# A change to a kernel

A Trainium2 kernel in raw Bass. Each change is traced through the code before it is run; then its result is given, and at the end why.

## The inputs

The reference program's inputs, by name, type and shape:

~~~text
x: float32 [4, 512, 128]
ctx_1024: float32 [4, 32, 128]
L0_attn_gate_w: float32 [128, 1, 7]
L0_attn_gate_b: float32 [128]
L0_attn_cand_w: float32 [128, 1, 7]
L0_attn_cand_b: float32 [128]
L0_attn_log_decay: float32 [128]
L0_attn_out_w: float32 [128, 128]
L0_attn_out_b: float32 [128]
L0_attn_norm_w: float32 [128]
L0_xattn_ln1_g: float32 [128]
L0_xattn_ln1_b: float32 [128]
L0_xattn_ln2_g: float32 [128]
L0_xattn_ln2_b: float32 [128]
L0_xattn_Wq: float32 [128, 1024]
L0_xattn_Wkv: float32 [128, 2048]
L0_xattn_Wo: float32 [1024, 128]
L0_ffn_Wq: float32 [128, 128]
L0_ffn_bq: float32 [128]
L0_ffn_Wk: float32 [128, 128]
L0_ffn_bk: float32 [128]
L0_ffn_Wv: float32 [128, 128]
L0_ffn_bv: float32 [128]
L0_ffn_Wo: float32 [128, 128]
L0_ffn_bo: float32 [128]
L0_ffn_router_w: float32 [128, 1]
L0_ffn_router_b: float32 [1]
L0_ffn_W1: float32 [4, 128, 512]
L0_ffn_b1: float32 [4, 512]
L0_ffn_W2: float32 [4, 512, 128]
L0_ffn_b2: float32 [4, 128]
L0_ffn_ln1_g: float32 [128]
L0_ffn_ln1_b: float32 [128]
L0_ffn_ln2_g: float32 [128]
L0_ffn_ln2_b: float32 [128]
L1_attn_norm1_w: float32 [128]
L1_attn_norm2_w: float32 [128]
L1_attn_conv_w: float32 [128, 4]
L1_attn_conv_b: float32 [128]
L1_attn_wq: float32 [128, 128]
L1_attn_wk: float32 [128, 128]
L1_attn_wv: float32 [128, 128]
L1_attn_wb: float32 [128, 16]
L1_attn_wa: float32 [128, 16]
L1_attn_wo: float32 [128, 128]
L1_attn_wg: float32 [128, 345]
L1_attn_wu: float32 [128, 345]
L1_attn_wd: float32 [345, 128]
L1_xattn_Wq: float32 [128, 128]
L1_xattn_bq: float32 [128]
L1_xattn_Wk: float32 [128, 128]
L1_xattn_bk: float32 [128]
L1_xattn_Wv: float32 [128, 128]
L1_xattn_bv: float32 [128]
L1_xattn_Wo: float32 [128, 128]
L1_xattn_bo: float32 [128]
L1_ffn_ln1_w: float32 [128]
L1_ffn_ln2_w: float32 [128]
L1_ffn_wqkv: float32 [192, 128]
L1_ffn_wo: float32 [128, 128]
L1_ffn_gate_w: float32 [8, 128]
L1_ffn_w13: float32 [8, 512, 128]
L1_ffn_w2: float32 [8, 128, 256]
~~~

## The kernel

This version passes the check below. Parts that the changes do not touch are left out, as marked.

~~~python
from contextlib import ExitStack
import numpy as np
import concourse.bass as bass
from concourse import mybir
ALU = mybir.AluOpType
ACT = mybir.ActivationFunctionType
AX = mybir.AxisListType
F32 = mybir.dt.float32
I32 = mybir.dt.int32
BF16 = mybir.dt.bfloat16
B, T, D = 4, 512, 128
H, HD = 16, 8
XH, XD = 16, 64
S = 32
KEYS = T + S
QB = T // 128
# ... lines 17 to 19 left out
FI, FC = 345, 3
# ... lines 21 to 29 left out
OUT_LAG = 8
# ... lines 31 to 57 left out
def program(nc, xT, ctxT, vecs, groups, out, stages=6):
    ctx = ExitStack()
    with ctx:
# ... lines 61 to 63 left out
        def sem(name):
            if name not in sem_of:
                sem_of[name] = ctx.enter_context(nc.semaphore(name))
            return sem_of[name]
        vec = sb("vec", NVEC)
        x_cur = sb("x_cur", B * T).rearrange("p (b t) -> p b t", b=B)
        x_aux = sb("x_aux", B * T).rearrange("p (b t) -> p b t", b=B)
        cent = sb("cent", B * T).rearrange("p (b t) -> p b t", b=B)
        dev = sb("dev", B * T).rearrange("p (b t) -> p b t", b=B)
# ... lines 73 to 82 left out
        wt = {}
# ... lines 84 to 91 left out
        ps = ctx.enter_context(nc.psum_tensor("ps", [128, 8, 512], F32))
        def v(name, i=0, n=1):
            c = VEC[name][0] + i
            return vec[:, c:c + n]
# ... lines 96 to 103 left out
        ident, ones = wt["ident"], wt["ones"]
# ... lines 105 to 124 left out
                e.matmul(ps[:, slot, 0:w], wt["centre"], src, start=True, stop=True).then_inc(sem("norm_mean"), 1)
# ... lines 126 to 179 left out
            def done(self, n):
                return sem("norm_done"), self.first + n + 1
        counts = {x: 0 for x in ("mean", "act", "sq")}
        def make_norm(*a, **k):
            n = Norm(*a, **k)
            N, A = len(n.chunks), len(n.on_act)
            n.first_mean, n.before = counts["mean"], n.first
            n.first_act, n.first_sq = counts["act"], counts["sq"]
            counts["mean"] += N if n.mean else 0
            counts["act"] += A
            counts["sq"] += N - A
            return n
# ... lines 192 to 223 left out
        def add_norms(*norms):
            items = [(n, b) for n in norms for b in range(len(n.chunks))]
            for n in norms[1:]:
                n.before = norms[0].first
            pe_steps.append(norm_pe(items))
            act_steps.append(norm_act(items))
            dve_steps.append(norm_dve(items))
        def batches(src, dst):
            return [(src[:, b, :], dst[:, b, :], T, b) for b in range(B)]
        def counted(name, base=0, step=1):
            return [(sem(name), base + step * (b + 1)) for b in range(B)]
        pe_steps, act_steps, dve_steps, pool_steps, sp_steps = [], [], [], [], []
        final = None
# ... lines 237 to 244 left out
        P = TAPS // 2
# ... lines 246 to 262 left out
        n_ctx = make_norm([(ctx_in[:, :], ctx_ln[:, :], B * S, 3)], [(sem("load_ctx"), 16)], gain="x_ln1_g",
                          bias="x_ln1_b", other_table=True)
# ... lines 265 to 336 left out
        if stages >= 2:
# ... lines 338 to 372 left out
            f_normed, f_squared, f_rooted = sem("f_normed"), sem("f_squared"), sem("f_rooted")
# ... lines 374 to 404 left out
            at7 = {u: n_ + 1 for n_, u in enumerate(uses7)}
            assert len(at7) == len(uses7) == 3 * XP + B + 8 * B
            qk_before = {u: n_ for n_, u in enumerate([u for u in uses7 if u[0] in ("q", "k", "m", "s", "fq", "fk")])}
# ... lines 408 to 416 left out
            def b2_pe(e):
                def free7(use):
                    if at7[use] > 1:
                        e.wait_ge(sem("bank7_read"), at7[use] - 1)
# ... lines 421 to 425 left out
                             start=True, stop=True).then_inc(sem("bank7_written"), 1)
                def early(use):
                    kind, b = use
                    free7(use)
                    if kind == "m":
                        e.wait_ge(sem("bank7_read"), at7["out", b])
# ... lines 432 to 439 left out
                    e.matmul(ps[:, 7, :], lhs, rhs, start=True, stop=True).then_inc(sem("bank7_written"), 1)
# ... lines 441 to 448 left out
                    e.wait_ge(sem("bank7_read"), at7["k", n])
# ... lines 450 to 578 left out
            def b2_act(e):
# ... lines 580 to 585 left out
                def exp(P, r):
# ... lines 587 to 589 left out
                    at_ = 2 * P % 4 + r
                    e.activation(prob_of(P, r).rearrange("p (a k) -> p a k", a=2), score_banks(r), ACT.Exp,
                                 bias=x_neg[:, at_:at_ + 1], accum_out=x_sums[:, at_:at_ + 1]).then_inc(sem("exp_done"), 1)
# ... lines 593 to 614 left out
                        f_root(e, early_at(i - 1)[1], sem("bank7_written"), qk_before[early_at(i - 1)] + 1,
                               sem("bank7_read"), at7[early_at(i - 1)])
# ... lines 617 to 622 left out
            def b2_dve(e):
# ... lines 624 to 631 left out
                def normalise(P):
                    at_ = 2 * P % 4
# ... lines 634 to 639 left out
                    e.wait_ge(sem("bank7_written"), qk_before["q", n] + 1)
                    if n >= 2:
                        e.wait_ge(sem("scored"), (n - 1) * 8)
                    e.tensor_scalar(x_qq[:, n % 2, :], ps[:, 7, :], 0.125, None, ALU.mult).then_inc(sem("bank7_read"), 1)
                def k_read(n):
                    e.wait_ge(sem("bank7_written"), qk_before["k", n] + 1)
                    for r in range(2):
                        i = e.tensor_copy(x_kt[64 * r:64 * r + 64, n % 2, MAIN[r]:MAIN[r] + T], ps[64 * r:64 * r + 64, 7, :])
                    i.then_inc(sem("bank7_read"), 1)
# ... lines 649 to 652 left out
                    e.tensor_copy(ot_of(g % 8), ps[:, 7, :]).then_inc(sem("bank7_read"), 1)
# ... lines 654 to 658 left out
                def total(b):
                    e.wait_ge(sem("b2_out"), b + 1)
                    e.tensor_tensor(x_aux[:, b, :], ps[:, 7, :], x_cur[:, b, :], ALU.add).then_inc(sem("bank7_read"), 1)
                def early_read(i):
                    if i % 4 == 3 and early_at(i - 2) and early_at(i - 2)[0] == "s":
                        f_scale(e, early_at(i - 2)[1])
                    for use in ([early_at(i - 1)] if i % 4 == 2 else [early_at(i)] if i % 4 == 3 else []):
                        if not use:
                            continue
                        kind, b = use
# ... lines 669 to 671 left out
                            f_square(e, b, sem("bank7_written"), count, sem("bank7_read"), at7[use])
                        elif kind == "fq":
                            e.wait_ge(sem("bank7_written"), count)
                            e.tensor_scalar(f_scr[:, 0, :], ps[:, 7, :], v("f_bq"), HD ** -0.5, ALU.add,
                                            ALU.mult).then_inc(sem("bank7_read"), 1)
                        elif kind == "fk":
                            e.wait_ge(sem("bank7_written"), count)
                            e.tensor_scalar(f_scr[:, 2, :], ps[:, 7, :], v("f_bk"), None,
                                            ALU.add).then_inc(sem("bank7_read"), 1)
# ... lines 681 to 712 left out
            def b2_pool(e):
                e.wait_ge(*b1_done)
                for n in range(XP):
# ... lines 716 to 719 left out
                    for r in range(2):
                        at_ = T * (1 - r)
# ... lines 722 to 733 left out
            f_written = {x: (sem("bank7_read"), at7[x, 0]) for x in ("fq", "fk")}
            b2_done = (sem("bank7_read"), at7["out", B - 1])
        def narrow(nth, src, src_ready, dst, tag, load, wq, wk, wv, wo, bias_v=None, rope=None, early=None, head=0, border=None):
# ... lines 737 to 747 left out
            if early is not None:
                at_ = lambda a, n: arena[:, a:a + n]
# ... lines 750 to 757 left out
            else:
                at_ = lambda a, n: arena[:, a:a + n]
# ... lines 760 to 793 left out
            EXTRA = {head + 1: ("v", 0, 0), head + 4: ("m", B - 1, 0), head + 8: ("s", B - 1, 0)} if early is not None else {}
# ... lines 795 to 814 left out
            at7 = {u: n_ + 1 for n_, u in enumerate(uses)}
# ... lines 816 to 822 left out
            def qk(e, b, j):
                if b and border is not None and b == 1:
# ... lines 825 to 827 left out
                    else:
                        e.wait_ge(b7_read, at7["qk", 0, NQ - 1])
                elif b:
                    e.wait_ge(*src_ready[b])
                    if border is not None and b == 2 and j == 0:
                        e.wait_ge(*border["bank7"])
                    if at7["qk", b, j] > 1:
                        e.wait_ge(b7_read, at7["qk", b, j] - 1)
                else:
                    e.wait_ge(*src_ready[0])
                    e.wait_ge(sem("b5_shift"), B * QB)
                    if j >= 2:
                        e.wait_ge(b7_read, at7["qk", b, j - 2])
                e.matmul(ps[:, bank_of(b, j), :], mats[j], src[:, b, :], start=True, stop=True).then_inc(written, 1)
            def score_step(e, step):
# ... lines 843 to 846 left out
                if border is not None and step == 0:
                    e.wait_ge(b7_read, at7["qk", 1, NQ - 1])
# ... lines 849 to 858 left out
            def turn_step(e, step):
                G, u = step // 16, step % 16
                if u == 5 and 1 <= G <= NG:
                    e.wait_ge(m_split, 4 * G)
                    if G == 1 and early is not None:
# ... lines 864 to 876 left out
            def border_value(e):
                e.wait_ge(*src_ready[0])
                e.wait_ge(sem("b5_heads"), B)
# ... lines 880 to 883 left out
            def pe(e):
                e.wait_ge(sem("load_" + load), 16)
                def pv(n_):
# ... lines 887 to 889 left out
                    if p == 0:
                        e.wait_ge(b7_read, at7["v", b, 0])
# ... lines 892 to 899 left out
                def out(b):
                    e.wait_ge(ot_done, batches_0 + b + 1)
                    e.wait_ge(b7_read, at7["out", b, 0] - 1)
                    e.matmul(ps[:, 7, :], wt[wo], ot, start=True, stop=True).then_inc(written, 1)
                for step in range(head, STEPS):
# ... lines 905 to 907 left out
                    extra = EXTRA.get(step)
                    if extra and extra[0] == "m":
                        e.wait_ge(*b2_done)
                        e.wait_ge(b7_read, at7[extra] - 1)
                        e.matmul(ps[:, 7, :], wt["centre"], x_aux[:, B - 1, :], start=True, stop=True).then_inc(written, 1)
                    if extra and extra[0] == "s":
# ... lines 914 to 921 stand in the diff
                        hg, h, k = G2 % 4, u % 4, u // 4
                        if u == 0:
                            e.wait_ge(m_rows, 16 * (G2 + 1))
# ... lines 925 to 928 left out
                        elif early is not None:
                            e.wait_ge(b7_read, at7["qk", 1, NQ - 1])
# ... lines 931 to 945 left out
                    if v_of(step) and v_of(step)[0] == "v":
                        b = v_of(step)[1]
                        if early is not None and b == 0:
                            e.wait_ge(*b2_done)
                        e.wait_ge(b7_read, at7["v", b, 0] - 1)
                        value(e, b, 7)
                    g, r = raw_group(step)
                    if r == 5 and g >= 0 and g % 4 == 3 and g < NG - 1:
                        out(g // 4)
                out(B - 1)
# ... lines 956 to 963 stand in the diff
                        e.wait_ge(m_turned, groups_0 + G)
                        if G >= 3:
                            e.wait_ge(m_rows, 16 * (G - 2))
# ... lines 967 to 974 left out
                    if 0 <= m < 16 * NG:
                        e.wait_ge(score2, m + 1)
                        if m >= 8:
# ... lines 978 to 985 stand in the diff
                        x, rest = scr_[:, 2 * w, :], scr_[:, 2 * w + 1, :]
                        if step == 0:
                            if early is not None and b == 0:
                                e.wait_ge(*f_written[("fq", "fk")[w]])
                            else:
                                e.wait_ge(qk_ready, ready_0 + 2 * b + w + 1)
                            if b:
                                e.wait_ge(parts_out, 16 * 8 * b)
                            i = e.tensor_copy(part[:, 0, :], x)
                        else:
                            e.wait_ge(s_, base + step)
                            if step == 1:
                                i = e.tensor_tensor(rest, x, part[:, 0, :], ALU.subtract)
                            elif step == 2:
                                i = e.tensor_copy(part[:, 1, :], rest)
                            else:
                                i = e.tensor_tensor(part[:, 2, :], rest, part[:, 1, :], ALU.subtract)
                        i.then_inc(s_, 1)
            def qk_read(e, b, j):
                to = scr_1 if b == 1 else dev
                e.wait_ge(written, at7["qk", b, j])
# ... lines 1007 to 1010 left out
                if rope:
# ... lines 1012 to 1014 left out
                    if j % 2:
                        e.wait_ge(b7_read, at7["qk", b, j])
                        e.tensor_tensor(to[:, j - 1, :], to[:, j - 1, :], to[:, j, :],
                                        ALU.add).then_inc(qk_ready, 1)
                else:
                    if j == 0:
                        i = e.tensor_scalar(to[:, 0, :], bank, v("f_bq"), SC, ALU.add, ALU.mult)
                    else:
                        i = e.tensor_scalar(to[:, 2, :], bank, v("f_bk"), None, ALU.add)
                    i.then_inc(b7_read, 1)
                    e.wait_ge(b7_read, at7["qk", b, j])
                    e.nop().then_inc(qk_ready, 1)
            def value_read(e, b, bank):
                e.wait_ge(written, at7["v", b, 0])
# ... lines 1029 to 1032 left out
                in_v = ps[:, bank, :].rearrange("p (k h d) -> p k h d", k=4, h=H)
                if bias_v:
                    bias = wt[bias_v].rearrange("p (h d) -> p h d", h=H).unsqueeze(1).to_broadcast([128, 4, H, HD])
                    e.tensor_tensor(out_v, in_v, bias, ALU.add).then_inc(b7_read, 1)
# ... lines 1037 to 1045 left out
            def dve(e):
                def total(b):
                    e.wait_ge(written, at7["out", b, 0])
                    if bias_v:
                        o = e.scalar_tensor_tensor(out=dst[:, b, :], in0=ps[:, 7, :], scalar=v("f_bo"),
                                                   in1=x_cur[:, b, :], op0=ALU.add, op1=ALU.add)
                    else:
                        o = e.tensor_tensor(dst[:, b, :], ps[:, 7, :], x_cur[:, b, :], ALU.add)
                    o.then_inc(b7_read, 1)
                def turn_back(b):
                    e.wait_ge(comb_done, groups_0 + 4 * (b + 1))
                    if b:
                        e.wait_ge(written, at7["out", b - 1, 0])
                    e.transpose(ot, comb.rearrange("p c r -> p (c r)")).then_inc(ot_done, 1)
                for step in range(head, STEPS):
                    G, u = step // 16, step % 16
                    use = EXTRA.get(step - 1, " ")
                    if use[0] == "m":
                        f_square(e, B - 1, written, at7[use], b7_read, at7[use])
                    if use[0] == "s":
# ... lines 1066 to 1073 stand in the diff
                            e.wait_ge(part_done, 4 * g + 4)
                            if g >= 2:
                                e.wait_ge(comb_done, groups_0 + g - 1)
                            e.transpose(turned[:, g % 2].rearrange("p c r -> p (c r)"),
# ... lines 1078 to 1085 left out
                        if r == 7 and g % 4 == 3 and g < NG - 1:
                            total(g // 4)
# ... lines 1088 to 1093 left out
                total(B - 1)
            def pool(e):
# ... lines 1096 to 1108 left out
                if early is None:
                    e.wait_ge(sem("b5_shift"), 1)
                else:
                    e.wait_ge(sem("ctx_turned"), XPAIRS - 2)
                    e.memset(ones_row, 1.0).then_inc(ones_set, 1)
                    split(e, 1, (0, 1))
# ... lines 1115 to 1120 left out
                def combine(g):
# ... lines 1122 to 1124 left out
                    e.tensor_tensor(comb[:, :, 8 * (g % 4):8 * (g % 4) + 8], turned[:, g % 2, :, 0:HD],
                                    rs.unsqueeze(2).to_broadcast([128, 16, HD]), ALU.mult).then_inc(comb_done, 1)
                if early is None:
                    e.wait_ge(sem("b5_sum"), B)
                    e.memset(ones_row, 1.0).then_inc(ones_set, 1)
                for G in range(NG + 3):
                    if (2 if early is not None else 1) <= G <= NG:
# ... lines 1132 to 1134 left out
                    if G % 4 < 2 and G // 4 + 1 < B and 16 * G >= head:
                        split(e, G // 4 + 1, (G % 4,))
            def pack(e, b, w, hg):
                heads = slice(4 * hg, 4 * hg + 4)
                for j in range(3):
                    r = 8 * j if w else 0
                    e.dma_start(packs[w][b % 2][hg][24 * j:24 * j + 24, :, :], scr[b, w, r:r + 24].rearrange(
                        "r (h t) -> r h t", h=H)[:, heads, :]).then_inc(packed[hg], 16)
            def sp(e):
                for b in range(B):
                    for i, ready in ((0, 1), (1, 3), (2, 4)):
                        for w in range(2):
                            e.wait_ge((split_q, split_k)[w], 4 * b + ready)
                            for r in ((i, i + 3) if w and i < 2 else (i,)):
                                e.dma_start(scr[b, w, 8 * r:8 * r + 8].rearrange("d (h t) -> (d h) t", h=H),
# ... lines 1150 to 1160 left out
                    if b == 0:
                        e.wait_ge(ones_set, nth + 1)
                        for a in range(2):
                            if a and early is not None:
                                e.wait_ge(sem("pv_done"), XP)
                            for hg in range(4):
                                e.dma_start(k_pack[a][hg][ROWS:ROWS + 3, :, :],
                                            ones_row.unsqueeze(1).to_broadcast([3, 4, T])).then_inc(ones_rows, 16)
# ... lines 1169 to 1183 left out
        if stages >= 3:
# ... lines 1185 to 1194 left out
            NI = E0 * C0
            def moe_pe(e):
                e.wait_ge(sem("load_wM0"), 16)
                def route(b):
                    e.wait_ge(*n3.done(b))
                    if b == 0:
                        e.wait_ge(*n3.done(3))
# ... lines 1202 to 1224 left out
            def moe_act(e):
                for n in range(B * NI):
# ... lines 1227 to 1229 left out
                    e.activation(act_r[:, n % 4, :], ps[:, n % 4, :], ACT.Relu,
                                 bias=v("f_b1", n % NI)).then_inc(sem("relu_done"), 1)
# ... lines 1232 to 1238 left out
            def moe_dve(e):
# ... lines 1240 to 1256 left out
                def total(b):
                    e.wait_ge(sem("moe_down"), (b + 1) * NI)
                    e.wait_ge(sem("masks"), b + 1)
                    link(e, e.tensor_tensor(x_aux[:, b, :], ps[:, 4 + b % 2, :], x_aux[:, b, :], ALU.add))
                    for ex in range(E0):
                        i = e.scalar_tensor_tensor(out=x_aux[:, b, :], in0=mask[:, b % 2, ex, :],
                                                   scalar=v("f_b2", ex), in1=x_aux[:, b, :], op0=ALU.mult, op1=ALU.add)
                        if ex < E0 - 1:
                            link(e, i)
                    i.then_inc(sem("b3_sum"), 1)
# ... lines 1267 to 1290 left out
        def gated(tag, per, rows, src, src_done, w_gate, w_up, w_down, act_r, weight=None, load=None, weight_ready=None,
                  extra=None):
            s_up, s_silu, s_prod, s_down = (sem(f"{tag}_{x}") for x in ("up", "silu", "prod", "down"))
            s_in = sem(tag + "_gated") if weight else s_prod
            extra = extra or {}
# ... lines 1296 to 1343 left out
                    extra["total"](e, b).then_inc(sem(tag + "_sum"), 1)
# ... lines 1345 to 1358 left out
        if stages >= 4:
# ... lines 1360 to 1476 left out
            def b4_act(e):
# ... lines 1478 to 1480 left out
                e.activation(split_i(g_alpha), tokens_by_i(ps[:, 0:B, :]), ACT.Sigmoid,
                             bias=v("four")).then_inc(sem("b4_act_read"), 1)
# ... lines 1483 to 1485 left out
                for n_, (sq, r, first) in enumerate(((k_sq, r_k, 2 * B), (q_sq, r_q, 4 * B))):
# ... lines 1487 to 1489 left out
                    for b in range(B):
                        x, done = r[:, b * T:b * T + T], n_ * B + b + 1
# ... lines 1492 to 1514 left out
                for n_ in range(NB - 1):
                    for a, js in enumerate(halves):
                        if n_:
                            e.wait_ge(state[a], n_)
                        e.activation(rank1[:, n_ % 2, js, :, BL], hist[:, n_, js, :], ACT.Copy,
                                     scale=gamma[:, n_:n_ + 1]).then_inc(carry[a], 1)
                    if n_ < PICKS - QK:
                        picked(QK + n_)
            def b4_dve(e):
# ... lines 1524 to 1534 left out
                a_, b_, g_, e_, z_ = (by_i(x) for x in (g_alpha, g_beta, g_gamma, g_to_end, g_z))
# ... lines 1536 to 1599 left out
                for n_ in range(NB):
# ... lines 1601 to 1613 left out
                    for a, js in enumerate(halves):
                        e.wait_ge(scan[a], 3 * n_ + 1)
                        e.tensor_reduce(neg_delta[:, n_, :, js], terms[:, slot, :, js, :], AX.X,
                                        ALU.add).then_inc(scan[a], 1)
                    if n_ < NB - 1:
# ... lines 1619 to 1625 left out
                        for a, js in enumerate(halves):
                            e.wait_ge(scan[a], 3 * n_ + 3)
                            e.wait_ge(carry[a], n_ + 1)
                            e.tensor_reduce(hist[:, n_ + 1, js, :], rank1[:, n_ % 2, js, :, :], AX.X,
                                            ALU.add).then_inc(state[a], 1)
# ... lines 1631 to 1635 left out
            for oc, (n0, size) in enumerate(OUT):
                at_ = n0 + size + (OUT_LAG if size == 32 else 4)
# ... lines 1638 to 1642 left out
            def output(e, oc, step):
                n0, size = OUT[oc]
                blks, t0, t1 = slice(n0, n0 + size), n0 * BL, (n0 + size) * BL
                if step == OUT_OPS:
                    e.wait_ge(sem("b4_mixed"), oc + 1)
                    e.tensor_tensor(x_aux[:, :, t0:t1], out_bank(oc)[:, :, 0:size * BL], x_cur[:, :, t0:t1],
                                    ALU.add).then_inc(sem("b4_h"), 1)
# ... lines 1650 to 1725 left out
            n = make_norm([(x_aux[:, b, :], hn[:, b, :], T, b) for b in range(B)], [(sem("b4_h"), len(OUT))] * B, gain="norm2_w",
                          eps="eps6", mean=False)
            add_norms(n)
            c = Carve()
            qc = c(B * T).rearrange("p (b t) -> p b t", b=B)
            pc = c(4 * T).rearrange("p (a h s) -> p a h s", a=4, h=H)
            kc = c(B * S).rearrange("p (b s) -> p b s", b=B)
            kblk = c(B * H * S).rearrange("p (b h s) -> p b h s", b=B, h=H)
# ... lines 1734 to 1736 left out
            inv5 = c(T)
            st5 = c(4 * H).rearrange("p (a h) -> p a h", a=4)
            bo5 = stat[:, 62:63]
            N5 = B * QB
            def b5_context_pe(e, b, i):
                if (b, i) == (0, 2):
                    e.wait_ge(sem("load_wE"), 16)
# ... lines 1744 to 1749 stand in the diff
                            i = e.matmul(ps[32 * r:32 * r + 32, 7, b_ * 128:b_ * 128 + 128], ctx_in[:, b_ * S:b_ * S + S],
                                         wt["c_Wv"], start=True, stop=True)
                    i.then_inc(sem("b5_proj"), 1)
            def b5_context_dve(e, b, i):
                if (b, i) == (1, 0):
# ... lines 1755 to 1797 stand in the diff
            def g_square(e, kind, b):
                if kind == "s":
                    e.wait_ge(bank7_r, r_0 + g_use("m", b))
                    if b:
                        e.wait_ge(*g_norms(b - 1)[1])
                else:
                    e.wait_ge(*g_norms(b)[0])
                e.activation(g_dev, g_cent if kind == "s" else x_cur[:, b, :], ACT.Square).then_inc(f_squared, 1)
            def g_root(e, kind, b):
                e.wait_ge(bank7_w, w_0 + g_use(kind, b))
                e.activation(g_dev, ps[:, 7, :], ACT.Ln, bias=v("eps5")).then_inc(bank7_r, 1)
                e.wait_ge(bank7_r, r_0 + g_use(kind, b))
                e.activation(g_dev, g_dev, ACT.Exp, scale=-0.5).then_inc(f_rooted, 1)
            def g_centred(e, b):
# ... lines 1812 to 1832 stand in the diff
                        for k in range(4):
                            i = e.matmul(ps[32 * k:32 * k + 32, bank, :], wt["v_mask"] if lhs is None else lhs[:, k, :],
# ... lines 1835 to 1850 stand in the diff
                            e.wait_ge(sem("b5_q"), b + 1)
                        if n_ >= 2:
                            e.wait_ge(sem("b5_shift"), n_ - 1)
                        e.matmul(ps[:, n_ % 2, :], qc[:, b, q * 128:q * 128 + 128], kblk[:, b, :, :], start=True,
                                 stop=True).then_inc(sem("b5_score"), 1)
                    if 2 <= n_ < N5 + 2:
                        m = n_ - 2
                        e.wait_ge(sem("b5_exp"), m + 1)
                        if m >= 2:
                            e.wait_ge(sem("b5_evac"), m - 1)
                        for k in range(4):
# ... lines 1862 to 1895 stand in the diff
                    if 2 <= n_ < N5 + 2:
                        m = n_ - 2
                        b, q = m // QB, m % QB
                        e.wait_ge(sem("b5_turn"), m + 1)
                        if b >= 2 and q == 0:
# ... lines 1901 to 1917 stand in the diff
                def total(b):
                    e.wait_ge(sem("b5_out"), b + 1)
# ... lines 1920 to 1926 stand in the diff
                        e.wait_ge(sem("b5_score"), n_ + 1)
                        link(e, e.tensor_reduce(st5[:, a, :], score, AX.X, ALU.max))
                        if n_ >= 4:
# ... lines 1930 to 1959 stand in the diff
            hn6 = c(B * T).rearrange("p (b t) -> p b t", b=B)
            n7 = make_norm(batches(x_aux, hn6), b6_res, gain="m_ln2_w", mean=False)
            add_norms(n7)
# ... lines 1963 to 1991 left out
            def r_exp(e, b):
                e.wait_ge(sem("r_shift"), b + 1)
                e.activation(r8[0], r8[0], ACT.Exp).then_inc(sem("r_exp"), 1)
# ... lines 1995 to 2000 left out
            def top2_a(e, b):
                pr = r8[0]
                lg = ps[:, 6, 0:QB * E1].rearrange("p (q e) -> p q e", q=QB)
                bc = lambda x: x.unsqueeze(2).to_broadcast([128, QB, E1])
# ... lines 2005 to 2007 left out
            def top2_b(e, b):
                pr, eq, sel1, p2, sel2, both = r8
                bc = lambda x: x.unsqueeze(2).to_broadcast([128, QB, E1])
                e.wait_ge(sem("r_exp"), b + 1)
                link(e, e.tensor_reduce(r1[1], pr, AX.X, ALU.add))
# ... lines 2013 to 2019 left out
                link(e, e.scalar_tensor_tensor(out=p2, in0=sel1, scalar=-2.0, in1=pr, op0=ALU.mult, op1=ALU.add))
# ... lines 2021 to 2025 left out
                link(e, e.tensor_tensor(r1[7], r1[3], r1[5], ALU.add))
                link(e, e.reciprocal(r1[7], r1[7]))
                link(e, e.tensor_tensor(both, sel1, sel2, ALU.add))
# ... lines 2029 to 2086 left out
            def w13_of(i, half):
                ex, k = i // C1, i % C1
                at_ = ex * 512 + half * 256 + k * 128
                return w13[:, at_:at_ + 128]
            gated("b6f", E1 * C1, 128, hn6, [n7.done(b) for b in range(B)], lambda i: w13_of(i, 0),
                  lambda i: w13_of(i, 1), lambda i: w2[:, i * 128:(i + 1) * 128], act6, load="wM1",
                  weight=lambda b, i: wide_w[:, b % 2, i // C1, :], weight_ready=lambda b: (sem("r_wide"), E1 * (b + 1)),
                  extra={"pe": pe_extra, "act": act_extra, "dve": dve_extra, "total": b6_total,
# ... lines 2095 to 2097 left out
            final = n
        def store(e):
            for b in range(B):
                e.wait_ge(*final.done(b))
                e.dma_start(out[:, b, :], x_cur[:, b, :]).then_inc(sem("stored"), 16)
# ... lines 2103 to 2227 left out
~~~

## The check

Each version is built for the chip and then run in the instruction-level simulator with its race detector on. The run must end, and the outputs must be finite and agree with the reference within bounds. A version can fail by a data race, a semaphore race, a deadlock, NaN or inf, wrong values, a read of memory that it has not written, or a refusal by the build. The simulator fills memory that was never written with NaN and refuses most reads of bytes that still belong to an earlier tile.

## Change 1, to the kernel above

~~~diff
--- before.py
+++ after.py
@@ -914,8 +914,8 @@
                         e.wait_ge(f_squared, B)
                         e.wait_ge(b7_read, at7[extra] - 1)
                         e.matmul(ps[:, 7, :], ones, f_dev, start=True, stop=True).then_inc(written, 1)
-                    if border is not None and step == 2:
-                        border["pe_last"](e)
+                    if border is not None:
+                        border["pe"](e, step)
                     m = step - LAG
                     if 0 <= m < 16 * NG:
                         G2 = m // 16
@@ -956,8 +956,8 @@
             def act(e):
                 for step in range(STEPS):
                     G, u = step // 16, step % 16
-                    if border is not None and step == 2:
-                        border["act_last"](e)
+                    if border is not None:
+                        border["act"](e, step)
                     if EXTRA.get(step, " ")[0] == "s":
                         f_root(e, B - 1, written, at7[EXTRA[step]], b7_read, at7[EXTRA[step]])
                     if u == 7 and 1 <= G <= NG:
@@ -978,8 +978,8 @@
                             e.wait_ge(part_done, (m - 8) // 4 + 1)
                         q0 = u // 4 * 128 if causal else 0
                         e.activation(p_t[:, m % 8, q0:T], ps[:, S1 + m % S2, q0:T], ACT.Exp).then_inc(exp_done, 1)
-            def split(e, b, which):
-                for step in range(4):
+            def split(e, b, which, part_steps=range(4)):
+                for step in part_steps:
                     for w in which:
                         s_, base = (split_q, split_k)[w], 4 * b
                         scr_, part = (split_scr, scr_1, dev, dev)[b], (parts if b else parts_0)[:, w, :, :]
@@ -1066,8 +1066,8 @@
                         f_scale(e, B - 1)
                     if G < NG:
                         max_step(e, step)
-                    if border is not None and step == 3:
-                        border["dve_last"](e)
+                    if border is not None:
+                        border["dve"](e, step)
                     g, r = raw_group(step)
                     if 0 <= g < NG:
                         if r == 0:
@@ -1744,6 +1744,10 @@
                     e.wait_ge(sem("load_ctx"), 16)
                     e.matmul(ps[:, 6, B * S:B * S + 1], wt["c_Wo"], v("c_bv"), start=True, stop=True)
                     e.matmul(ps[:, 6, 0:B * S], wt["c_Wk"], ctx_in[:, :], start=True, stop=True).then_inc(sem("b5_proj"), 1)
+                if b and i == 2:
+                    a_mean(e, b - 1)
+                if b >= 2 and i == 0:
+                    a_var(e, b - 2)
                 if (b, i) == (0, 3):
                     for b_ in range(B):
                         for r in range(4):
@@ -1755,43 +1759,89 @@
                     e.wait_ge(sem("b5_proj"), 1)
                     link(e, e.tensor_scalar(kc, ps[:, 6, 0:B * S].rearrange("p (b s) -> p b s", b=B), v("c_bk"),
                                             HD ** -0.5, ALU.add, ALU.mult))
-                    e.tensor_tensor(bo5, ps[:, 6, B * S:B * S + 1], v("c_bo"), ALU.add)
+                    e.tensor_tensor(bo5, ps[:, 6, B * S:B * S + 1], v("c_bo"), ALU.add).then_inc(sem("b5_blocks"), 1)
                 if (b, i) == (1, 1):
                     e.wait_ge(sem("b5_proj"), 2)
                     e.tensor_tensor(vblk.rearrange("p b c n -> p (b c) n"),
                                     ps[:, 7, :].rearrange("p (k n) -> p k n", n=32),
                                     wt["v_mask"].unsqueeze(1).to_broadcast([128, 4 * B, 32]), ALU.mult)
-                if (b, i) in ((1, 2), (2, 0), (2, 1), (2, 2)):
-                    b_ = ((1, 2), (2, 0), (2, 1), (2, 2)).index((b, i))
-                    i = e.tensor_tensor(kblk[:, b_, :, :], kc[:, b_, :].unsqueeze(1).to_broadcast([128, H, S]),
+                if b and i == 2:
+                    a_square(e, b - 1)
+                if b >= 2 and i == 1:
+                    a_keep(e, b - 2)
+                if (b, i) in ((2, 0), (2, 1), (3, 0), (3, 1)):
+                    b_ = ((2, 0), (2, 1), (3, 0), (3, 1)).index((b, i))
+                    o = e.tensor_tensor(kblk[:, b_, :, :], kc[:, b_, :].unsqueeze(1).to_broadcast([128, H, S]),
                                         v("head_mask", 0, H).unsqueeze(2).to_broadcast([128, H, S]), ALU.mult)
                     if b_ == B - 1:
-                        i.then_inc(sem("b5_blocks"), 1)
+                        o.then_inc(sem("b5_blocks"), 1)
+                if (b, i) == (B - 1, FC - 1):
+                    a_scale(e, 0)
+            def b5_context_act(e, b, i):
+                if (b, i) == (B - 1, FC - 1):
+                    e.preload_act_table_set("natural_log_exp_and_others")
+                    a_root(e, 0)
+                    a_root(e, 1)
+            bank7_w, bank7_r = sem("bank7_written"), sem("bank7_read")
+            a_w, a_r = len(qk_before), len(at7)
+            def a_done(b):
+                return f_normed, B + b + 1
+            def a_mean(e, b):
+                if b == 0:
+                    e.wait_ge(sem("b5_blocks"), 1)
+                e.wait_ge(sem("b4f_sum"), b + 1)
+                if b:
+                    e.wait_ge(bank7_r, a_r + 2 * b - 1)
+                e.matmul(ps[:, 6, :], wt["centre"], x_aux[:, b, :], start=True, stop=True).then_inc(bank7_w, 1)
+            def a_var(e, b):
+                e.wait_ge(f_squared, B + b + 1)
+                if b:
+                    e.wait_ge(bank7_r, a_r + 2 * b)
+                e.matmul(ps[:, 7, :], ones, dev[:, b, :], start=True, stop=True).then_inc(bank7_w, 1)
+            def a_square(e, b):
+                e.wait_ge(bank7_w, a_w + 2 * b + 1)
+                e.tensor_copy(cent[:, b, :], ps[:, 6, :]).then_inc(bank7_r, 1)
+                e.wait_ge(bank7_r, a_r + 2 * b + 1)
+                e.tensor_tensor(dev[:, b, :], cent[:, b, :], cent[:, b, :], ALU.mult).then_inc(f_squared, 1)
+            def a_keep(e, b):
+                e.wait_ge(bank7_w, a_w + 2 * b + 2)
+                e.tensor_copy(dev[:, b, :], ps[:, 7, :]).then_inc(bank7_r, 1)
+            def a_root(e, b):
+                if b < 2:
+                    e.wait_ge(bank7_r, a_r + 2 * b + 2)
+                    e.activation(dev[:, b, :], dev[:, b, :], ACT.Ln, bias=v("eps5")).then_inc(a_ln, 1)
+                else:
+                    e.wait_ge(bank7_w, a_w + 2 * b + 2)
+                    e.activation(dev[:, b, :], ps[:, 7, :], ACT.Ln, bias=v("eps5")).then_inc(bank7_r, 1)
+                if b < 2:
+                    e.wait_ge(a_ln, b + 1)
+                else:
+                    e.wait_ge(bank7_r, a_r + 2 * b + 2)
+                e.activation(dev[:, b, :], dev[:, b, :], ACT.Exp, scale=-0.5).then_inc(f_rooted, 1)
+            def a_scale(e, b):
+                e.wait_ge(f_rooted, B + b + 1)
+                e.tensor_tensor(x_cur[:, b, :], cent[:, b, :], dev[:, b, :], ALU.mult).then_inc(f_normed, 1)
+            a_ln = sem("b5_inv")
             def b4_total(e, b):
                 link(e, e.tensor_tensor(x_aux[:, b, :], ps[:, 4 + b % 2, :], x_aux[:, b, :], ALU.add))
                 return e.tensor_tensor(x_aux[:, b, :], x_aux[:, b, :], x_cur[:, b, :], ALU.add)
             gated("b4f", FC, FW, hn, [n.done(b) for b in range(B)],
                   lambda i: wt["wg"][:, i * FW:(i + 1) * FW], lambda i: wt["wu"][:, i * FW:(i + 1) * FW],
                   lambda i: wt["wd"][0:FW, i * 128:(i + 1) * 128], act4,
-                  extra={"total": b4_total, "pe": b5_context_pe, "dve": b5_context_dve})
-            n = make_norm(batches(x_aux, x_cur), counted("b4f_sum"), other_table=True)
-            add_norms(n)
-            final = n
+                  extra={"total": b4_total, "pe": b5_context_pe, "dve": b5_context_dve, "act": b5_context_act})
         if stages >= 5:
-            fin5 = final
             border = {}
             g_cent, g_dev = cent[:, 0, :], cent[:, 1, :]
-            bank7_w, bank7_r = sem("bank7_written"), sem("bank7_read")
-            w_0, r_0 = len(qk_before), len(at7)
+            w_0, r_0 = a_w + 2 * B, a_r + 2 * B
             def g_use(kind, b):
                 return 3 * b + ("m", "s", "t").index(kind) + 1
             def g_norms(b):
-                return [(f_normed, B + 2 * b + k) for k in (1, 2)]
+                return [(f_normed, 2 * B + 2 * b + k) for k in (1, 2)]
             def g_pe(e, kind, b):
                 if kind == "m":
                     e.wait_ge(sem("b5_sum"), b + 1)
                 else:
-                    e.wait_ge(f_squared, B + 2 * b + (1 if kind == "s" else 2))
+                    e.wait_ge(f_squared, 2 * B + 2 * b + (1 if kind == "s" else 2))
                 e.wait_ge(bank7_r, r_0 + g_use(kind, b) - 1)
                 lhs, rhs = (wt["centre"], x_aux[:, b, :]) if kind == "m" else (ones, g_dev)
                 e.matmul(ps[:, 7, :], lhs, rhs, start=True, stop=True).then_inc(bank7_w, 1)
@@ -1812,21 +1862,23 @@
                 e.wait_ge(bank7_w, w_0 + g_use("m", b))
                 e.tensor_copy(g_cent, ps[:, 7, :]).then_inc(bank7_r, 1)
             def g_scale(e, kind, b):
-                e.wait_ge(f_rooted, B + 2 * b + (1 if kind == "s" else 2))
+                e.wait_ge(f_rooted, 2 * B + 2 * b + (1 if kind == "s" else 2))
                 if kind == "s":
                     e.wait_ge(bank7_r, r_0 + g_use("s", b))
                     e.tensor_tensor(x_cur[:, b, :], g_cent, g_dev, ALU.mult).then_inc(f_normed, 1)
                 else:
                     e.scalar_tensor_tensor(out=x_aux[:, b, :], in0=x_cur[:, b, :], scalar=v("m_ln1_w"), in1=g_dev,
                                            op0=ALU.mult, op1=ALU.mult).then_inc(f_normed, 1)
+            QUERY_AT = (1, 2, 4)
             def b5_pe(e):
                 def query(b):
-                    e.wait_ge(*fin5.done(b))
-                    if b:
-                        e.wait_ge(sem("b5_q"), b)
-                    e.matmul(ps[:, 6, :], wt["c_Wq"], x_cur[:, b, :], start=True, stop=True).then_inc(sem("b5_proj"), 1)
+                    e.wait_ge(*a_done(b))
+                    if b >= 2:
+                        e.wait_ge(sem("b5_q"), b - 1)
+                    e.matmul(ps[:, 4 + b % 2, :], wt["c_Wq"], x_cur[:, b, :], start=True, stop=True).then_inc(sem("b5_proj"), 1)
                 def pv(b):
                     e.wait_ge(sem("b5_evac"), QB * (b + 1))
+                    e.wait_ge(sem("b5_q"), B)
                     if b:
                         e.wait_ge(sem("b5_heads"), b)
                     for bank, lhs in ((4, vblk[:, b]), (5, None)):
@@ -1835,16 +1887,15 @@
                                          ptc[:, b % 2, k, :], start=True, stop=True)
                     i.then_inc(sem("b5_pv"), 1)
                 def outp(b):
-                    e.wait_ge(sem("b5_q"), B)
                     e.wait_ge(sem("b5_heads"), b + 1)
                     if b:
                         e.wait_ge(sem("b5_sum"), b)
                     e.matmul(ps[:, 6, :], wt["c_Wo"], oc[:, b % 2, :], start=True, stop=True).then_inc(sem("b5_out"), 1)
-                e.wait_ge(*fin5.done(B - 1))
+                e.wait_ge(sem("b5_blocks"), 2)
                 query(0)
-                e.wait_ge(sem("b5_blocks"), 1)
+                a_var(e, 2)
                 e.wait_ge(sem("load_wF"), 16)
-                for n_ in range(N5 + 9):
+                for n_ in range(N5 + 6):
                     b, q = n_ // QB, n_ % QB
                     if n_ < N5:
                         if q == 0:
@@ -1862,34 +1913,48 @@
                             i = e.transpose(ps[:, 2 + m % 2, k * 128:k * 128 + 128], pc[:, m % 4, 4 * k:4 * k + 4, :],
                                             ident)
                         i.then_inc(sem("b5_turn"), 1)
-                    if 1 <= n_ < B:
-                        query(n_)
+                    if n_ in QUERY_AT:
+                        query(QUERY_AT.index(n_) + 1)
+                    if n_ == 0:
+                        a_mean(e, 3)
+                    if n_ == 1:
+                        a_var(e, 3)
+                    if n_ in (N5, N5 + 1):
+                        for j in range(2):
+                            border["pe_qk"](e, 0, 2 * (n_ - N5) + j)
+                    for kind, at_ in (("m", 10), ("s", 11), ("t", 13)):
+                        if (n_ - at_) % 4 == 0 and 0 <= (n_ - at_) // 4 < 2:
+                            g_pe(e, kind, (n_ - at_) // 4)
                     if (n_ - 6) % 4 == 0 and 0 <= (n_ - 6) // 4 < B:
                         pv((n_ - 6) // 4)
                     if (n_ - 9) % 4 == 0 and 0 <= (n_ - 9) // 4 < B:
                         outp((n_ - 9) // 4)
-                    for kind, at_ in (("m", 11), ("s", 12), ("t", 14)):
-                        if (n_ - at_) % 4 == 0 and 0 <= (n_ - at_) // 4 < B:
-                            g_pe(e, kind, (n_ - at_) // 4)
-                    if n_ in (N5, N5 + 1):
-                        for j in range(2):
-                            border["pe_qk"](e, 0, 2 * (n_ - N5) + j)
-                    if n_ == N5 + 4:
-                        for j in range(4):
-                            border["pe_qk"](e, 1, j)
-                    if n_ == N5 + 6:
-                        border["pe_v"](e)
+                for j in range(4):
+                    border["pe_qk"](e, 1, j)
+                border["pe_v"](e)
             def b5_act(e):
                 def query(b):
                     e.wait_ge(sem("b5_proj"), 3 + b)
-                    e.activation(qc[:, b, :], ps[:, 6, :], ACT.Identity, bias=v("c_bq")).then_inc(sem("b5_q"), 1)
+                    e.activation(qc[:, b, :], ps[:, 4 + b % 2, :], ACT.Identity, bias=v("c_bq")).then_inc(sem("b5_q"), 1)
+                def inverse(b):
+                    e.wait_ge(sem("b5_pv"), b + 1)
+                    if b:
+                        e.wait_ge(sem("b5_heads"), b)
+                    e.activation(inv5, ps[:, 5, :], ACT.Ln).then_inc(sem("b5_inv"), 1)
+                    e.wait_ge(sem("b5_inv"), 2 + 2 * b + 1)
+                    e.activation(inv5, inv5, ACT.Exp, scale=-1.0).then_inc(sem("b5_inv"), 1)
                 query(0)
-                for n_ in range(N5 + 11):
-                    for step, kind, at_ in ((g_root, "t", 15), (g_square, "s", 12), (g_root, "s", 13), (g_square, "t", 14)):
-                        if (n_ - at_) % 4 == 0 and 0 <= (n_ - at_) // 4 < B:
+                a_root(e, 2)
+                for n_ in range(N5 + 4):
+                    if n_ == N5 + 3:
+                        inverse(B - 1)
+                    for step, kind, at_ in ((g_root, "t", 14), (g_square, "s", 11), (g_root, "s", 12), (g_square, "t", 13)):
+                        if (n_ - at_) % 4 == 0 and 0 <= (n_ - at_) // 4 < 2:
                             step(e, kind, (n_ - at_) // 4)
-                    if 2 <= n_ <= B:
-                        query(n_ - 1)
+                    if n_ == 2:
+                        a_root(e, 3)
+                    if n_ - 1 in QUERY_AT:
+                        query(QUERY_AT.index(n_ - 1) + 1)
                     if n_ < N5:
                         e.wait_ge(sem("b5_shift"), n_ + 1)
                         e.activation(pc[:, n_ % 4, :, :], pc[:, n_ % 4, :, :], ACT.Exp).then_inc(sem("b5_exp"), 1)
@@ -1901,17 +1966,11 @@
                             e.wait_ge(sem("b5_pv"), b - 1)
                         e.copy(ptc[:, b % 2, :, q * 128:q * 128 + 128],
                                ps[:, 2 + m % 2, :].rearrange("p (k q) -> p k q", k=4)).then_inc(sem("b5_evac"), 1)
-                    if (n_ - 7) % 4 == 0 and 0 <= (n_ - 7) // 4 < B:
-                        b = (n_ - 7) // 4
-                        e.wait_ge(sem("b5_pv"), b + 1)
-                        if b:
-                            e.wait_ge(sem("b5_heads"), b)
-                        e.activation(inv5, ps[:, 5, :], ACT.Ln).then_inc(sem("b5_inv"), 1)
-                        e.wait_ge(sem("b5_inv"), 2 * b + 1)
-                        e.activation(inv5, inv5, ACT.Exp, scale=-1.0).then_inc(sem("b5_inv"), 1)
+                    if n_ < N5 and (n_ - 7) % 4 == 0 and n_ >= 7:
+                        inverse((n_ - 7) // 4)
             def b5_dve(e):
                 def heads(b):
-                    e.wait_ge(sem("b5_inv"), 2 * b + 2)
+                    e.wait_ge(sem("b5_inv"), 2 + 2 * b + 2)
                     if b >= 2:
                         e.wait_ge(sem("b5_out"), b - 1)
                     e.tensor_tensor(oc[:, b % 2, :], ps[:, 4, :], inv5, ALU.mult).then_inc(sem("b5_heads"), 1)
@@ -1920,7 +1979,10 @@
                     e.scalar_tensor_tensor(out=x_aux[:, b, :], in0=ps[:, 6, :], scalar=bo5,
                                            in1=x_cur[:, b, :], op0=ALU.add, op1=ALU.add).then_inc(sem("b5_sum"), 1)
                 hs = lambda x: x.unsqueeze(2).to_broadcast([128, H, S])
-                for n_ in range(N5 + 10):
+                a_scale(e, 1)
+                for n_ in range(N5 + 2):
+                    if (n_ - 10) % 4 == 0 and 0 <= (n_ - 10) // 4 < 2:
+                        total((n_ - 10) // 4)
                     if n_ < N5:
                         a = n_ % 4
                         score = ps[:, n_ % 2, :].rearrange("p (h s) -> p h s", h=H)
@@ -1930,30 +1992,54 @@
                             e.wait_ge(sem("b5_turn"), n_ - 3)
                         e.tensor_tensor(pc[:, a, :, :], score, hs(st5[:, a, :]),
                                         ALU.subtract).then_inc(sem("b5_shift"), 1)
-                    if (n_ - 8) % 4 == 0 and 0 <= (n_ - 8) // 4 < B:
-                        heads((n_ - 8) // 4)
-                    if (n_ - 10) % 4 == 0 and 0 <= (n_ - 10) // 4 < B:
-                        total((n_ - 10) // 4)
-                    if (n_ - 15) % 4 == 0 and 0 <= (n_ - 15) // 4 < B - 1:
-                        g_scale(e, "t", (n_ - 15) // 4)
-                    if (n_ - 11) % 4 == 0 and 0 <= (n_ - 11) // 4 < B:
-                        g_centred(e, (n_ - 11) // 4)
-                    if (n_ - 13) % 4 == 0 and 0 <= (n_ - 13) // 4 < B:
-                        g_scale(e, "s", (n_ - 13) // 4)
+                    if n_ == 0:
+                        a_scale(e, 2)
+                    if n_ == 1:
+                        a_square(e, 3)
+                    if n_ == 3:
+                        a_scale(e, 3)
+                    if (n_ - 14) % 4 == 0 and 0 <= (n_ - 14) // 4 < 1:
+                        g_scale(e, "t", (n_ - 14) // 4)
+                    if (n_ - 10) % 4 == 0 and 0 <= (n_ - 10) // 4 < 2:
+                        g_centred(e, (n_ - 10) // 4)
+                    if (n_ - 12) % 4 == 0 and 0 <= (n_ - 12) // 4 < 2:
+                        g_scale(e, "s", (n_ - 12) // 4)
                     if n_ in (N5, N5 + 1):
                         for j in range(2):
                             border["dve_qk"](e, 0, 2 * (n_ - N5) + j)
-                    if n_ == N5 + 2:
-                        border["split"](e, 0, (0, 1))
-                    if n_ in (N5 + 8, N5 + 9):
-                        for j in range(2):
-                            border["dve_qk"](e, 1, 2 * (n_ - N5 - 8) + j)
+                    if (n_ - 8) % 4 == 0 and 0 <= (n_ - 8) // 4 < 3:
+                        heads((n_ - 8) // 4)
+                border["split"](e, 0, (0, 1), (0, 1))
+                total(2)
+                heads(3)
+                border["split"](e, 0, (0, 1), (2, 3))
+                g_scale(e, "t", 1)
+                total(3)
+                for j in range(4):
+                    border["dve_qk"](e, 1, j)
                 border["dve_v"](e)
             pe_steps.append(b5_pe)
             act_steps.append(b5_act)
             dve_steps.append(b5_dve)
-            border.update(pe_last=lambda e: g_pe(e, "t", B - 1), act_last=lambda e: g_root(e, "t", B - 1),
-                          dve_last=lambda e: g_scale(e, "t", B - 1), bank7=(bank7_r, r_0 + 3 * B))
+            CHAIN = {("m", 2): 1, ("s", 2): 6, ("t", 2): 11, ("m", 3): 16, ("s", 3): 21, ("t", 3): 26}
+            def chain_pe(e, step):
+                for (kind, b), at_ in CHAIN.items():
+                    if step == at_:
+                        g_pe(e, kind, b)
+            def chain_act(e, step):
+                for (kind, b), at_ in CHAIN.items():
+                    if kind != "m" and step == at_ + 1:
+                        g_root(e, kind, b)
+                    if kind != "t" and step == at_ + 3:
+                        g_square(e, "s" if kind == "m" else "t", b)
+            def chain_dve(e, step):
+                for (kind, b), at_ in CHAIN.items():
+                    if step == at_ + (1 if kind == "m" else 2):
+                        if kind == "m":
+                            g_centred(e, b)
+                        else:
+                            g_scale(e, kind, b)
+            border.update(pe=chain_pe, act=chain_act, dve=chain_dve, bank7=(bank7_r, r_0 + 3 * B))
             b6_res = narrow(1, x_aux, [g_norms(b)[1] for b in range(B)], x_aux, "b6", "wF", "m_q", "m_k", "m_v", "m_wo",
                             rope=("m_qr", "m_kr"), border=border)
             c = Carve()
~~~

### Trace

1. Hunks in order.
   - `narrow`: `pe_last`/`act_last`/`dve_last` (steps 2 and 3) become per-step `border["pe"|"act"|"dve"]`. `split` gains `part_steps`.
   - `b5_context_pe`: adds `a_mean` (bank 6) and `a_var` (bank 7).
   - `b5_context_dve`: `b5_blocks` now counts 2. Adds `a_square`, `a_keep`, `a_scale(0)`. The kblk steps move.
   - `b5_context_act` is new: `a_root(0)` and `a_root(1)`, with `a_ln` being `b5_inv`. The generic norm after b4f goes.
   - The g chain's bases move by B or 2B. Queries move from bank 6 to banks 4/5. Loops in `b5_pe/act/dve` are shortened, and g norms 2 and 3 move into `narrow` by `CHAIN`.

2. Is `a_w + 2b + 1/2` the real count? PE issues mean0 (1,2), var0 (2,0), mean1 (2,2), var1 (3,0), mean2 (3,2), var2 before the b5 loop, mean3 at n_=0, var3 at n_=1. That gives 1..8 in order. The unchanged `(0, 3)` test disagrees with `FC = 3` if i only reaches 2. Its matmul must run for `b5_proj` to reach 2, so the PE hook has some i=3. Whether that hook also sees i=0 rests on the left-out loop of `gated`.

3. Is `bank7_r` counted by one ordered chain? DVE gives square0=1, keep0=2, square1=3, keep1=4, square2=5. ACT root2 gives 6, DVE square3 gives 7, ACT root3 gives 8. Could square3 satisfy root2's own `wait_ge(bank7_r, a_r + 6)`? DVE runs `a_scale(e, 2)` at n_=0, before square3 at n_=1. It waits `f_rooted >= B+3`, which is root2's Exp, after its Ln and wait. Root3 waits `bank7_w a_w+8`, which follows `f_squared B+4` from square3. Closed.

4. Bank reuse. Mean0 overwrites bank 6 after `b5_blocks >= 1`, attached to the `bo5` read, with the kc read linked before it. Mean1, 2 and 3 wait r=1, 3, 5, the preceding squares. Var0 overwrites bank 7, read by the vblk multiply at (1,1). It waits `f_squared B+1`, incremented later on the strict-FIFO DVE queue. Var1 waits r=2, var2 r=4, var3 r=6. None is early.

5. SBUF hazards of the a chain. `cent` is written by the copy, then `wait_ge(bank7_r, a_r + 2b + 1)` precedes the square, as the Trainium skill's Vector page demands for a same-engine read after write. `a_keep` overwrites `dev` only after var has read it (`bank7_w`). `a_root` separates Ln and Exp by `a_ln` 1, 2 or r=6, 8. `a_scale` waits Exp, transitively later than its `cent` write. Copying PSUM to fp32 SBUF is legal on DVE.

6. Can the context hooks deadlock? Mean(b-1) at (b,2) needs `b4f_sum >= b`, and DVE at (b,2) then waits for it. This requires total(b-1) before DVE's hook at (b,2); those lines are left out. At (3,2), DVE a_scale(0) waits ACT a_root(0), which needs only keep0 at (2,1). Root1 needs keep1 at (3,1). No printed cycle.

7. `b5_inv` is shared. Roots 0 and 1 raise it to 2. Inverse(b) waits `2 + 2*b + 1`: 3, 5, 7, 9. Heads waits 4, 6, 8, 10. All increments are on ACT. Counts agree.

8. Queries. Query0 writes bank 4, whose last reader is b4f total(2). PE passed `b4f_sum >= 3` in mean2. Query1 writes bank 5, read by total(3); mean3 waited for sum 4. Query2 and 3 wait `b5_q` 1 and 2. ACT reads them at n_=2, 3, 5. PE needs q=2 at n_=4, q=3 at 8 and q=4 at 12, plus `b5_q B` in pv at 6. `b5_proj` is 2 before query0, so `3 + b` holds. kblk is ready by `b5_blocks >= 2`. Score0 in bank 0 is behind PE's waits for the products of the last down.

9. Start of the b5 loop. PE n_=0: score0, mean3; DVE n_=0: score0, a_scale2 (root2 needs var2, already issued). PE n_=1: var3 waits square3, DVE n_=1. ACT n_=2: root3, then query1. DVE n_=3: a_scale3, and PE n_=4 query3 uses it. No cycle.

10. Middle trip. PE 9 outp0 needs DVE 8 heads0 and ACT 7 inverse0. DVE 10 starts with total0, then score10 and centred0. PE 10 issues score10 before `g_pe m,0`, so DVE's score10 finds its input. Chain: ACT 11 square, PE 11 s, ACT 12 root, DVE 12 scale, ACT 13 square, PE 13 t, ACT 14 root, DVE 14 scale. `g_pe m,1` at 14 waits r_0+3 from ACT 14. Closed.

11. Tail. PE 16 issues border qk 0,1 after `b5_shift 16` and `f_normed 2B+2` (DVE 14). DVE 16 reads them, then heads2. PE 17 issues qk 2,3, t1, outp2. PE 18 pv3 needs evac 16 (ACT 17) and heads 3. ACT 18 runs root t1, ACT 19 inverse3. DVE then does split 0/1, total2, heads3, split 2/3, scale t1, total3. PE 21 outp3 needs heads 4 and sum 3, both available before DVE waits for out 4. The divided split waits `s_ >= base+2` and `+3`, unchanged values.

12. Batch 1 qk moves after the PE loop. The transpose banks 2 and 3 were evacuated before pv3 (`b5_evac 16`), and banks 0 and 1 follow qk 0's reads. `bank_of` is left out, but it was safe ahead of outp3 before and now runs later. `scr_1` is written only after split 0.

13. `CHAIN` for b=2: PE m 1, DVE 2, ACT square 4, PE s 6, ACT 7, DVE 8, ACT square 9, PE t 11, ACT 12, DVE 13. For b=3: PE 16, 21, 26; DVE ends at 28. Counts: m2 waits r_0+6, m3 waits r_0+9, with `b5_sum` 3 and 4 done. `g_square s,3` waits `g_norms(2)[1]`, step 13, before overwriting `g_dev`. All directions run to a later or equal step.

14. Does `narrow` use bank 7 or cent[0:2] within steps 1 to 28? `if border is not None and b == 2 and j == 0: e.wait_ge(*border["bank7"])` guards qk(2,0) with r_0+12. Were that qk placed before PE step 26, PE would wait for its own later `g_pe`. Its step is left out. Pool splits batch 2 at G=4, step 64, so a later place is plausible. Users of `cent` in `narrow`'s carving are also left out; `scr_1` is unseen.

15. Removed norm: every other norm's base comes from a running count, so none goes stale. `final = n` of stage 4 is replaced by the later one at stages=6. f_normed, f_squared and f_rooted bases are all 2B after four a norms: consistent.

16. Forecast: the printed counts, banks and cross-engine orders all close. The riskiest new access is square3's `bank7_r` increment beside root2's, closed by `a_scale(e, 2)` at n_=0. Residual risk lies in the unseen places of qk(2,0), of the gated total and of `cent`. A pass is expected.

Verdict before the run: it passes the check (chance of passing: 72 in 100).

### Result

The version passed the check. It also gave the right result on a Trainium2 chip.

## Why change 1 passed

A near version failed with a data race:

~~~text
PsumBankConflict: PSUM bank conflict (core 0): DVE READ(ps) and the earlier PE WRITE(ps) both use PSUM bank 6, partitions 0-31, and nothing orders them: the earlier instruction is PE instruction #3716 and engine DVE is only synchronized with PE instructions through #3715.
Prior Instruction I-6537 :  PE Matmult wait:S[b5_q]>=1 out=[dt.float32@ps_set+3072:[[4096, 128], [1, 512]]] in=[dt.float32@x_cur_set+512:[[2048, 128], [1, 512]], dt.float32@wE_sb_set:[[544, 128], [1, 128]]] start_tensor_calc=True stop_tensor_calc=True tile_size=(128, 128) tile_position=(0, 0)  update:S[b5_proj]++1
[cut]
~~~

From that version to this one:

~~~diff
--- before.py
+++ after.py
@@ -1870,13 +1870,14 @@
                     e.scalar_tensor_tensor(out=x_aux[:, b, :], in0=x_cur[:, b, :], scalar=v("m_ln1_w"), in1=g_dev,
                                            op0=ALU.mult, op1=ALU.mult).then_inc(f_normed, 1)
-            QUERY_AT = (1, 2, 5)
+            QUERY_AT = (1, 2, 4)
             def b5_pe(e):
                 def query(b):
                     e.wait_ge(*a_done(b))
-                    if b:
-                        e.wait_ge(sem("b5_q"), b)
-                    e.matmul(ps[:, 6, :], wt["c_Wq"], x_cur[:, b, :], start=True, stop=True).then_inc(sem("b5_proj"), 1)
+                    if b >= 2:
+                        e.wait_ge(sem("b5_q"), b - 1)
+                    e.matmul(ps[:, 4 + b % 2, :], wt["c_Wq"], x_cur[:, b, :], start=True, stop=True).then_inc(sem("b5_proj"), 1)
                 def pv(b):
                     e.wait_ge(sem("b5_evac"), QB * (b + 1))
+                    e.wait_ge(sem("b5_q"), B)
                     if b:
                         e.wait_ge(sem("b5_heads"), b)
@@ -1887,5 +1888,4 @@
                     i.then_inc(sem("b5_pv"), 1)
                 def outp(b):
-                    e.wait_ge(sem("b5_q"), B)
                     e.wait_ge(sem("b5_heads"), b + 1)
                     if b:
@@ -1936,5 +1936,5 @@
                 def query(b):
                     e.wait_ge(sem("b5_proj"), 3 + b)
-                    e.activation(qc[:, b, :], ps[:, 6, :], ACT.Identity, bias=v("c_bq")).then_inc(sem("b5_q"), 1)
+                    e.activation(qc[:, b, :], ps[:, 4 + b % 2, :], ACT.Identity, bias=v("c_bq")).then_inc(sem("b5_q"), 1)
                 def inverse(b):
                     e.wait_ge(sem("b5_pv"), b + 1)
~~~

The easiest place to break was PSUM bank 6 early in the `b5_pe` loop. `a_mean(e, 3)` writes bank 6 at n_=0, and DVE reads it in `a_square(e, 3)` at n_=1. In the near version `query(1)` also wrote `ps[:, 6, :]` at n_=1, waiting only for `a_done(1)` and `b5_q >= 1`. Neither follows that square. The message names this matmul: `wait:S[b5_q]>=1`, source `x_cur_set+512` (batch 1), bank 6. The DVE read is likely the `tensor_copy` of `a_square(e, 3)`, since the message does not print it.

The line that keeps it right writes the queries to `ps[:, 4 + b % 2, :]`. The next bank 6 writer after mean 3 is then `outp(0)`, which waits `b5_heads >= 1`. DVE issues `heads(0)` at n_=8, behind the square on its in-order queue.

Banks 4 and 5 are guarded as well. `b4f_sum` 3 and 4 precede queries 0 and 1, `b5_q` 1 and 2 precede queries 2 and 3, and `b5_q >= B` precedes `pv`.

The deciding rule is the PSUM skill page's: two engines must be kept apart per bank and quadrant. The message reports the same conflict.

The trace in hindsight. The forecast was right. Step 8 decided most of it: it closed banks 4 and 5 with the right counts. Step 4 checked what each mean overwrites, but no step asked who writes bank 6 after mean 3; step 10 quotes the `b5_heads` dependence of `outp(0)` without using it for that. Step 16 ranked the `bank7_r` increment riskiest, while the near run failed in bank 6. Steps 2, 6, 8 (score 0), 12 and 14 rested partly on left-out lines or inference. The pass settles, for the simulator, the placement of qk(2,0), the order of the gated total and the use of `cent`; the chip run gave the right result too.

To carry over. When work from one phase is interleaved into another, list every writer of each shared PSUM bank in the new issue order, and check that each next writer waits for the previous contents' reader, not only for its own chain's semaphore.
